# A change to a kernel

A Trainium2 kernel in Tile. Each change is traced through the code before it is run; then its result is given, and at the end why.

## The inputs

From the reference program:

~~~python
kernel_name = 'mk_gnn_preln_d1_gnn_r8_ca77dd'
_drawn_inputs = setup_inputs
def setup_inputs(seed: int=0):
    np.random.seed(seed)
    _w = jnp.asarray
    def _rec_inputs():
        import jax
        import jax.numpy as jnp
        _gk = jax.random.key(seed)
        x = -0.000202 + 1 * jax.random.normal(jax.random.fold_in(_gk, 1), (6250, 128), jnp.float32)
        src = jax.random.randint(jax.random.fold_in(_gk, 2), (200000,), 0, 6250, jnp.int32)
        dst = jnp.minimum((6250 * jax.random.uniform(jax.random.fold_in(_gk, 3), (200000,)) ** 2.0).astype(jnp.int32), 49999)
        _o = jnp.argsort(dst, stable=True)
        src = src[_o]
        dst = dst[_o]
        edge_attr_20 = jax.random.uniform(jax.random.fold_in(_gk, 11), (200000, 20), jnp.float32, 0.0, 1)
        edge_weight1 = jax.random.uniform(jax.random.fold_in(_gk, 13), (200000, 1), jnp.float32, 0.0, 1)
        return (x, src, dst, edge_attr_20, edge_weight1)
    x, src, dst, edge_attr_20, edge_weight1 = _rec_inputs()
    def _L0_gnn_setup():
        import jax, jax.numpy as jnp
        import numpy as np
        N_ATOMS = 6250
        N_PAIRS = 200000
        F = 128
        NF = 128
        RBF = 20
        LOG2 = float(np.log(2.0))
        def shifted_softplus(x):
            return jax.nn.softplus(x) - LOG2
        key = jax.random.key(seed)
        ks = jax.random.split(key, 12)
        inv = lambda n: 1.0 / np.sqrt(n)
        return {'atomic_embedding': jax.random.normal(ks[0], (N_ATOMS, F), jnp.float32), 'pair_indices': jax.random.randint(ks[1], (2, N_PAIRS), 0, N_ATOMS, jnp.int32), 'f_ij': jax.random.uniform(ks[2], (N_PAIRS, RBF), jnp.float32), 'f_ij_cutoff': jax.random.uniform(ks[3], (N_PAIRS, 1), jnp.float32), 'W_in': jax.random.normal(ks[4], (F, NF), jnp.float32) * inv(F), 'W_f1': jax.random.normal(ks[5], (RBF, NF), jnp.float32) * inv(RBF), 'b_f1': jnp.zeros((NF,), jnp.float32), 'W_f2': jax.random.normal(ks[6], (NF, NF), jnp.float32) * inv(NF), 'b_f2': jnp.zeros((NF,), jnp.float32), 'W_o1': jax.random.normal(ks[7], (NF, F), jnp.float32) * inv(NF), 'b_o1': jnp.zeros((F,), jnp.float32), 'W_o2': jax.random.normal(ks[8], (F, F), jnp.float32) * inv(F), 'b_o2': jnp.zeros((F,), jnp.float32)}
    _L0_gnn_all = _L0_gnn_setup()
    _L0_gnn_in = {k: v for k, v in _L0_gnn_all.items() if k in ('W_in', 'W_f1', 'b_f1', 'W_f2', 'b_f2', 'W_o1', 'b_o1', 'W_o2', 'b_o2')}
    del _L0_gnn_all
    return {'x': x, 'src': src, 'dst': dst, 'edge_attr_20': edge_attr_20, 'edge_weight1': edge_weight1, 'L0_gnn_W_in': _L0_gnn_in['W_in'], 'L0_gnn_W_f1': _L0_gnn_in['W_f1'], 'L0_gnn_b_f1': _L0_gnn_in['b_f1'], 'L0_gnn_W_f2': _L0_gnn_in['W_f2'], 'L0_gnn_b_f2': _L0_gnn_in['b_f2'], 'L0_gnn_W_o1': _L0_gnn_in['W_o1'], 'L0_gnn_b_o1': _L0_gnn_in['b_o1'], 'L0_gnn_W_o2': _L0_gnn_in['W_o2'], 'L0_gnn_b_o2': _L0_gnn_in['b_o2']}
def setup_inputs(seed=0):
    import zlib
    import numpy as np
    out = dict(_drawn_inputs(seed))
    spreads = {'L0_gnn_b_f1': (0.0, 0.1),
     'L0_gnn_b_f2': (0.0, 0.1),
     'L0_gnn_b_o1': (0.0, 0.1),
     'L0_gnn_b_o2': (0.0, 0.1)}
    factors = {}
    for name, (base, spread) in spreads.items():
        noise = np.random.default_rng([zlib.crc32(name.encode()), seed]).standard_normal(out[name].shape)
        drawn = base * np.exp(spread * noise) if base else spread * noise
        out[name] = jnp.asarray(drawn.astype(out[name].dtype))
    for name, factor in factors.items():
        out[name] = (out[name] * factor).astype(out[name].dtype)
    return out
~~~

## The kernel

This version passes the check below. Parts that the changes do not touch are left out, as marked.

~~~python
from contextlib import ExitStack
import concourse.bass as bass
import concourse.tile as tile
from concourse import mybir
from concourse._compat import with_exitstack
F32 = mybir.dt.float32
BF16 = mybir.dt.bfloat16
I32 = mybir.dt.int32
I16 = mybir.dt.int16
F16 = mybir.dt.float16
AF = mybir.ActivationFunctionType
ALU = mybir.AluOpType
AX = mybir.AxisListType
PSUM = bass.MemoryType.PSUM
DRAM = bass.MemoryType.DRAM
SP = mybir.EngineType.SP
EPS = 1e-5
P = 128
SC = 1024
SEG = 512
GRP = 16
CAP = 32
OVC = 64
# ... lines 24 to 32 stand in the diff
LEARLY = 8
LLATE = 16
LCAP = 7
PW = 387
MW = 388
PREP_GAP = 9
TAIL_AHEAD = 5
WIN = 21
WSEG = 256
HB = 64
NR = 3 * WIN
NACC = 4
FPARTS = ((0, 3), (3, 2), (5, 1))
CQ = 16
EARLY_N = 256
ZMAX = 60.0
@with_exitstack
def tile_gnn(ctx: ExitStack, tc: tile.TileContext, x, fB, cT, srcT, srcr, dstr, win_, wf1, wf2, bias, bo1c, wo1,
             wo2, consts, ident, cmap, out, n_edges):
    nc = tc.nc
    N = out.shape[0]
    NP = x.shape[0]
    NB, RB, BE = fB.shape
    EP = NB * BE
    KF = 6 * RB
    K1 = KF + 3
    FE = RB * BE // P
    NSC = EP // SC
    HALF = NSC // 2
    spread = big(NSC)
    NCH = -(-n_edges // P)
    NQ = -(-NCH // 4)
    NPT = NP // P
    groups = node_groups(NP)
    tgroups = [(g * 512, min(4, (NP - g * 512) // P)) for g in range(-(-NP // 512))]
    NG = len(groups)
    caps = base_caps(NP, NSC)
    ACC_R = NP + P
    GN = NP // GRP
# ... lines 72 to 78 stand in the diff
    splain = [q for q in range(NQ) if q not in mpi]
    plain = {q: n for n, q in enumerate(splain)}
    NS = len(splain)
    LB, LE = listed(NS) if spread else (0, 0)
    CE = min(128, EP // P) if spread else EP // P
    CB = min(4 * NS + 64, EP // P) if spread else 0
    lend = splain[LE - 1] if LE else 0
    scat = [0] * (NQ + 60)
    for q in splain:
        scat[q + (2 if LB <= plain[q] < LE else 4)] += min(4, NCH - 4 * q)
    NW = (LE - LB) // SW
    LR = P * NW
    wend = [splain[LB + SW * (w + 1) - 1] for w in range(NW)]
    for w in range(NW):
        scat[wend[w] + 16] += 1
    for q in mpq[1::2] + mpq[-1:] * (len(mpq) % 2):
        scat[q + 10] += 1
    RET = max(120, sum(scat) - 64)
    ret_at = min(i for i in range(len(scat)) if sum(scat[:i + 1]) >= RET)
    cp = ctx.enter_context(tc.tile_pool(name="cp", bufs=1))
    dp = ctx.enter_context(tc.tile_pool(name="dp", bufs=1, space=DRAM))
    edge = ctx.enter_context(ExitStack())
    ld = edge.enter_context(tc.tile_pool(name="ld", bufs=3))
    wk = edge.enter_context(tc.tile_pool(name="wk", bufs=2))
    sp_ = edge.enter_context(tc.tile_pool(name="sp", bufs=4))
    ps = edge.enter_context(tc.tile_pool(name="ps", bufs=2, space=PSUM))
    accs = []
    for k in range(NACC):
        a_ = dp.tile([ACC_R + LR, P], F32, name=f"acc{k}")
        accs.append(a_)
    tab = dp.tile([NP * 3, P], BF16, name="tab")
    reld = dp.tile([NSC, SC], BF16, name="reld")
    src16 = dp.tile([NSC, SC], I16, name="src16")
    fsd = dp.tile([NB, 3, RB * BE], BF16, name="fsd")
    dropd = dp.tile([P, EP // P], BF16, name="dropd")
    con = cp.tile([P, 16], F32, name="con")
    fmax = cp.tile([P, NB], F32, name="fmax")
    zcol = cp.tile([P, 4], F32, name="zcol")
    loads = {}
    st = {}
    fst = {}
    idt = cp.tile([P, P], F32, name="idt")
    x_sb = cp.tile([P, NPT, P], F32, name="x_sb")
    win_sb = cp.tile([P, P], F32, name="win_sb")
    w1f = wk.tile([K1, P], F32, tag="a", name="w1f")
    w2 = cp.tile([P, P], F32, name="w2")
    bf = wk.tile([P, P], F32, tag="dg", name="bf", bufs=1)
    bo2b = cp.tile([P, P], F32, name="bo2b")
    bo1_sb = cp.tile([P, 1], F32, name="bo1_sb")
    nbo1 = cp.tile([P, 1], F32, name="nbo1")
    srcT_sb = cp.tile([P, EP // P], I16, name="srcT_sb")
# ... lines 130 to 136 stand in the diff
    tri = cp.tile([P, P], BF16, name="tri")
    onesb = cp.tile([P, P], BF16, name="onesb")
    onesf = cp.tile([P, P], F32, name="onesf")
    thr = cp.tile([P, GRP - 1], F32, name="thr")
    ge = cp.tile([P, 4 * RKQ, GRP + 1], BF16, name="ge")
    dropT = cp.tile([P, EP // P], BF16, name="dropT")
    mos = []
    for i in range(2):
        mo_ = cp.tile([P, PW + 1], BF16, name=f"mo{i}")
        mos.append(mo_)
    rowid = con[:, 0:1]
    wgt = con[:, 1:2]
    wgt2 = con[:, 2:3]
    trash = con[:, 3:4]
    half = con[:, 4:5]
    lane = con[:, 13:14]
    off = con[:, 14:15]
    def zero_piece(eng, k, j, parts=1):
        v = accs[k][:ACC_R].rearrange("(p t) f -> p (t f)", p=P).rearrange("p (r e) -> r p e", r=ZR)
        w = ACC_R // ZR // parts
        for h in range(parts):
            eng.dma_start(v[j][:, h * w:(h + 1) * w], zero[:, :w])
    def zero_list(k, j):
        v = accs[k][ACC_R:].rearrange("(p t) f -> p (t f)", p=P)
        a, b = j * LR // ZL, (j + 1) * LR // ZL
        nc.sync.dma_start(v[:, a:b], zero[:, :b - a])
    def rows(t, o, T):
        n = min(T, 2)
        return t[o:o + T * P, :].rearrange("(h p t) f -> p h (t f)", p=P, t=n)
    def wide(t, T):
        return t.rearrange("p (h t) f -> p h (t f)", t=min(T, 2))
    def nodes(t, o, T):
        return t[:, o:o + T * P].rearrange("f (h p t) -> f h t p", p=P, t=min(T, 2))
    def tiles(t, T):
        return t[:, :T].rearrange("f (h t) p -> f h t p", t=min(T, 2))
    def xt_load(g):
        o, T = groups[g]
        nc.sync.dma_start(wide(x_sb[:, o // P:o // P + T], T), rows(x, o, T))
    pst = {}
    def prep_stat(g):
        o, T = groups[g]
        bn = wk.tile([P, 4, 6], F32, tag="bn", name="bn", bufs=1)
        mv = wk.tile([P, 4, 2], F32, tag="mv", name="mv", bufs=1)
        for t in range(T):
            nc.vector.bn_stats(bn[:, t], x_sb[:, o // P + t])
        for t in range(T):
            nc.vector.bn_aggr(mv[:, t], bn[:, t])
        var = wk.tile([P, 4], F32, tag="var", name="var", bufs=1)
        nc.vector.tensor_scalar(var[:, :T], mv[:, :T, 1], EPS, None, op0=ALU.add)
        pst[g] = {"mv": mv, "var": var}
    def prep_rs0(g):
        T = groups[g][1]
        r0 = wk.tile([P, 4], F32, tag="r0", name="r0", bufs=1)
        nc.scalar.activation(r0[:, :T], pst[g]["var"][:, :T], AF.Ln)
        nc.scalar.activation(r0[:, :T], r0[:, :T], AF.Exp, scale=-0.5)
        pst[g]["r0"] = r0
    def prep_norm(g):
        o, T = groups[g]
        rs = wk.tile([P, 4], F32, tag="rs", name="rs", bufs=1)
        r0 = pst[g]["r0"]
        nc.vector.tensor_tensor(rs[:, :T], r0[:, :T], r0[:, :T], op=ALU.mult)
        nc.vector.tensor_tensor(rs[:, :T], rs[:, :T], pst[g]["var"][:, :T], op=ALU.mult)
        nc.vector.tensor_scalar(rs[:, :T], rs[:, :T], -0.5, 1.5, op0=ALU.mult, op1=ALU.add)
        nc.vector.tensor_tensor(rs[:, :T], rs[:, :T], r0[:, :T], op=ALU.mult)
        xn = wk.tile([P, 2, P], F32, tag="rm", name="xn", bufs=1)
        for t in range(T):
            nc.vector.tensor_scalar(xn[:, t], x_sb[:, o // P + t], pst[g]["mv"][:, t, 0:1], rs[:, t:t + 1],
                                    op0=ALU.subtract, op1=ALU.mult)
        pst[g]["xn"] = xn
    def prep_tp(g):
        T = groups[g][1]
        hps = ps.tile([P, 4, P], F32, tag="B", name="hps", bufs=4)
        for t in range(T):
            nc.tensor.transpose(hps[:, t, :], pst[g]["xn"][:, t, :], idt)
        pst[g]["hps"] = hps
    def prep_relu(g):
        T = groups[g][1]
        h = wk.tile([P, 2, P], F32, tag="h", name="h", bufs=1)
        nc.scalar.activation(h[:, :T], pst[g]["hps"][:, :T], AF.Relu)
        pst[g]["h"] = h
    def prep_mm(g):
        T = groups[g][1]
        xps = ps.tile([P, 4, P], F32, tag="B", name="xps", bufs=4)
# ... lines 220 to 279 left out
        wn = ld.tile([P, 2, P], BF16, tag="wn", name="wn")
# ... lines 281 to 309 left out
    def sb_load(k):
        qs = splain[2 * k:2 * k + 2]
        t_ = ld.tile([P, 2 * SEG], I16, tag="sb", name="sb", bufs=4)
        for j, q in enumerate(qs):
            if j and q == qs[0] + 1 and q % 2:
                continue
            n = 2 if j == 0 and len(qs) > 1 and qs[1] == q + 1 and q % 2 == 0 else 1
# ... lines 317 to 332 left out
    def l_base(w):
        return ACC_R + P * (NW - 1 - w)
# ... lines 335 to 340 left out
    def l_count(g):
        t = ps.tile([P, 512], F32, tag="B", name="lcnt", bufs=4)
# ... lines 343 to 346 left out
        lst["cnt", g] = t
    def l_dup(w, g):
# ... lines 349 to 351 left out
        nc.vector.tensor_scalar(lst["dup", w][:, 16 * g:16 * g + 16], lst.pop(("cnt", gg))[:, :16], wgt2, None,
# ... lines 353 to 363 left out
        t = ps.tile([P, 512], F32, tag="B", name="lpre", bufs=4)
# ... lines 365 to 397 left out
        t = ps.tile([P, 512], F32, tag="B", name="lid", bufs=4)
# ... lines 399 to 411 left out
    def l_start(j):
        mp["L", j] = {"so": idl[:, j:j + 1]}
    def l_dg(j):
        dg = wk.tile([P, P], F32, tag="h", name="ldg", bufs=1)
        nc.scalar.mul(dg, idt, idl[:, j:j + 1])
        mp["L", j]["dg"] = dg
    def l_same(j):
        eq = wk.tile([P, P], F32, tag="rm", name="leq", bufs=1)
        nc.vector.tensor_scalar(eq, mp["L", j].pop("row")[:, :P], idl[:, j:j + 1], None, op0=ALU.is_equal)
        mp["L", j]["eq"] = eq
    def l_sum(j):
        t = ps.tile([P, 512], F32, tag="B", name="lsum", bufs=4)
        for k in range(NACC):
            nc.tensor.matmul(t[:, :P], mp["L", j]["eq"], lst["m", j][:, k], start=(k == 0), stop=(k == NACC - 1))
        nc.tensor.matmul(t[:, P:P + 1], mp["L", j]["eq"], wgt, start=True, stop=True)
        mp["L", j]["sum"] = t
    def l_copy(j):
        s = sp_.tile([P, 132], F32, tag="os", name="os", bufs=4)
        nc.scalar.copy(s[:, :P + 1], mp["L", j].pop("sum")[:, :P + 1])
        mp["L", j]["os"] = s
    def l_ji(j):
        jd = sp_.tile([P, 2], F32, tag="ojd", name="ojd", bufs=3)
        nc.vector.tensor_scalar(jd[:, 0:1], idl[:, j:j + 1], trash, None, op0=ALU.subtract)
        nc.vector.scalar_tensor_tensor(jd[:, 1:2], mp["L", j]["os"][:, P:P + 1], wgt2, jd[:, 0:1], op0=ALU.is_lt,
                                       op1=ALU.mult)
        mp["L", j]["jd"] = jd
# ... lines 438 to 440 left out
        wn = loads[q // 2][2]
# ... lines 442 to 456 left out
    def s2_copy(q):
        xc = wk.tile([P, 4, P], F32, tag="xc", name="xc")
        for c in range(4):
            nc.scalar.mul(xc[:, c, :], st[q]["xg"][:, c, :], late["c", q // CQ][:, 4 * (q % CQ) + c:4 * (q % CQ) + c + 1])
        st[q]["xc"] = xc
    def s2_m(q):
        if q in mpi:
            m = part_new(q)
        elif plainq(q):
            m = ms[plain[q] % 2]
        else:
            m = sp_.tile([P, 4, 132], F32, tag="s", name="s")
        nc.vector.tensor_tensor(m[:, :, :P], st[q]["W"], st[q]["xc"], op=ALU.mult)
        st[q]["m"] = m
    def s3_pe(q):
        if not plainq(q):
            return
        m = st[q]["m"]
        st[q]["p"] = []
        for h in range(2):
            pp = ps.tile([P, 2, 256], F32, tag="B", name="pp", bufs=4)
            for c in range(2):
                k = 2 * h + c
                nc.tensor.matmul(pp[:, c, :129], st[q]["eq"][:, k, :], m[:, k, :129], start=True, stop=True)
            st[q]["p"].append(pp)
    def s3_copy(q, h):
        if not plainq(q):
            return
        if h == 0:
            st[q]["s"] = sp_.tile([P, 4, 132], F32, tag="s", name="s")
        nc.scalar.copy(st[q]["s"][:, 2 * h:2 * h + 2, :129], st[q]["p"][h][:, :, :129])
    def s3_idx(q):
        if not plainq(q):
            return
        s = st[q]["s"]
        jf = sp_.tile([P, 4], F32, tag="jf", name="jf")
        g = plain[q] // 4
        if late.get("jg") != g:
            late["jg"] = g
            late["jd"] = sp_.tile([P, 16], F32, tag="jd", name="jd", bufs=2)
            n16 = min(16, 4 * NS - 16 * g)
            nc.vector.tensor_scalar(late["jd"][:, :n16], srcT_sb[:, 16 * g:16 * g + n16], trash, None,
                                    op0=ALU.subtract)
        k = 4 * (plain[q] % 4)
        jd = late["jd"][:, k:k + 4]
        nc.vector.scalar_tensor_tensor(jf, s[:, :, 128], wgt2, jd, op0=ALU.is_lt, op1=ALU.mult)
        st[q]["jf"] = jf
    def s3_ji(q):
        if not plainq(q):
            return
        ji = sp_.tile([P, 4], I32, tag="ji", name="ji")
        nc.scalar.activation(ji, st[q]["jf"], AF.Identity, bias=trash)
        st[q]["ji"] = ji
    def acc_of(k):
        if k < K1_END:
            return 0
        if k < K2_END:
            return k % 2
        if k < K3_END:
            return k % 3
        if k < RET:
            return k % 4
        return 1 + k % 3
    sc_n = [0]
    def scatter(s, ji, rows=ACC_R):
        k = acc_of(sc_n[0])
        sc_n[0] += 1
        nc.gpsimd.indirect_dma_start(out=accs[k][:rows, :], out_offset=bass.IndirectOffsetOnAxis(ap=ji, axis=0), in_=s,
                                     in_offset=None, compute_op=ALU.add)
    rk = {}
    mp = {}
    def rank_group(r):
        qs = mpq[RKQ * r:RKQ * r + RKQ]
        nc4 = 4 * len(qs)
        srcf = wk.tile([P, 4 * RKQ], F32, tag="srcf", name="srcf", bufs=1)
        o = 4 * (NS + RKQ * r)
        nc.vector.tensor_copy(srcf[:, :nc4], srcT_sb[:, o:o + nc4])
        srcf = srcf[:, :nc4]
        n = [P, nc4, GRP - 1]
        nc.vector.tensor_tensor(ge[:, :nc4, 1:GRP], srcf.unsqueeze(2).to_broadcast(n),
# ... lines 537 to 542 stand in the diff
        nc.vector.scalar_tensor_tensor(loc[:, :nc4], cnt[:, :nc4], float(-GN), srcf, op0=ALU.mult, op1=ALU.add)
        ext = wk.tile([P, 4 * RKQ, 3], BF16, tag="ext", name="ext")
# ... lines 545 to 551 stand in the diff
        o = ps_t.rearrange("p (j c) -> p j c", c=4 * w)
        v = src.rearrange("p (j c) -> p j c", c=4 * w)
        for k in range(1, 4):
            nc.tensor.matmul(o[:, :, k * w:], onesb, v[:, :, :(4 - k) * w], start=False, stop=(k == 3))
    def rank_count(r):
        n = rk[r]["n"]
        t = ps.tile([P, 512], F32, tag="B", name="rkp", bufs=4)
        before_me(t[:, :n * GRP], rk[r]["G"].rearrange("p x g -> p (x g)"), GRP)
        rk[r]["ps"] = t
    def rank_own(r):
        n = rk[r]["n"]
        pr = wk.tile([P, 4 * RKQ, GRP], F32, tag="pr", name="pr", bufs=1)[:, :n]
        nc.vector.tensor_tensor(pr, rk[r]["ps"][:, :n * GRP].rearrange("p (x g) -> p x g", g=GRP), rk[r]["G"],
                                op=ALU.mult)
        rank = wk.tile([P, 4 * RKQ], F32, tag="rank", name="rank", bufs=1)[:, :n]
        nc.vector.tensor_reduce(rank, pr, axis=AX.X, op=ALU.add)
        ov = wk.tile([P, 4 * RKQ], BF16, tag="ov", name="ov", bufs=1)[:, :n]
        nc.vector.tensor_scalar(ov, rank, float(CAP), None, op0=ALU.is_ge)
        rk[r]["rank"], rk[r]["ov"] = rank, ov
    def rank_over(r):
        t = ps.tile([P, 512], F32, tag="B", name="rko", bufs=4)
        before_me(t[:, :rk[r]["n"]], rk[r]["ov"], 1)
        rk[r]["po"] = t
    def rank_slot(r):
        n = rk[r]["n"]
        po = rk[r]["po"][:, :n]
        ov = rk[r]["ov"]
        a = wk.tile([P, 4 * RKQ], F32, tag="ra", name="ra", bufs=1)[:, :n]
        nc.vector.scalar_tensor_tensor(a, rk[r]["cnt"], float(CAP), rk[r]["rank"], op0=ALU.mult, op1=ALU.add)
        t = wk.tile([P, 4 * RKQ], F32, tag="rt", name="rt", bufs=1)
        tn = t[:, :n]
        nc.vector.scalar_tensor_tensor(tn, po, float(GRP * CAP), a, op0=ALU.add, op1=ALU.subtract)
        nc.vector.tensor_tensor(tn, tn, ov, op=ALU.mult)
        nc.vector.tensor_tensor(a, a, tn, op=ALU.add)
        nc.vector.scalar_tensor_tensor(tn, po, float(OVC), ov, op0=ALU.is_ge, op1=ALU.mult)
        pos = wk.tile([P, 4 * RKQ], F32, tag="pos", name="pos")
        nc.vector.scalar_tensor_tensor(pos[:, :n], tn, 4096.0, a, op0=ALU.mult, op1=ALU.add)
        o = 4 * (NS + RKQ * r)
        nc.vector.tensor_copy(dropT[:, o:o + n], tn)
        rk[r] = {"pos": pos, "ext": rk[r]["ext"]}
    def perm_oh(q):
        r, j = divmod(mpi[q], RKQ)
        pm = wk.tile([P, 4, SLOTS], BF16, tag="pm", name="pm")
        for c in range(4):
            nc.vector.tensor_scalar(pm[:, c], iot[:, :SLOTS], rk[r]["pos"][:, 4 * j + c:4 * j + c + 1], None,
                                    op0=ALU.is_equal)
        mp.setdefault(q, {})["pm"] = pm
    def high(t):
        return t.bitcast(BF16)[:, :, 1::2]
    def part_new(q):
        mp.setdefault(q, {})["pt"] = wk.tile([P, 4, PW], F32, tag="pt", name="pt")
        return mp[q]["pt"]
    def part_rem(q, k):
        pt = mp[q]["pt"]
        a = pt[:, :, (k - 1) * P:k * P]
        nc.vector.tensor_tensor(pt[:, :, k * P:(k + 1) * P], a, high(a), op=ALU.subtract)
        if k == 2:
            del st[q]
    def part_ext(q):
        r, j = divmod(mpi[q], RKQ)
        nc.scalar.copy(mp[q]["pt"][:, :, 3 * P:PW], rk[r]["ext"][:, 4 * j:4 * j + 4])
    def permute(q, s):
        t = ps.tile([P, 512], F32, tag="B", name="pq", bufs=4)
        for c in range(4):
            nc.tensor.matmul(t[:, :PW], mp[q]["pm"][:, c, s * P:(s + 1) * P], high(mp[q]["pt"][:, c:c + 1, :PW])[:, 0],
                             start=(c == 0), stop=(c == 3))
        mp[q]["q", s] = t
    def perm_out(q, s):
        mp[q]["ms", s] = wk.tile([P, MW], BF16, tag=f"ms{s}", name="mst", bufs=RND + max(EXTRA, 2 * s))
        nc.scalar.copy(mp[q]["ms", s][:, :PW], mp[q].pop(("q", s))[:, :PW])
    def over_pe(q):
        qs = mpq[mpi[q] // 2 * 2:mpi[q] + 1]
        t = ps.tile([P, 512], F32, tag="B", name="po", bufs=4)
        for c in range(4):
            for h, p in enumerate(qs):
                nc.tensor.matmul(t[h * OVC:(h + 1) * OVC, :PW], mp[p]["pm"][:, c, GRP * CAP:],
                                 high(mp[p]["pt"][:, c:c + 1, :PW])[:, 0], start=(c == 0), stop=(c == 3))
        mp[q]["po"] = t, len(qs) * OVC
    def over_out(q):
        t, n = mp[q].pop("po")
# ... lines 632 to 648 left out
        t = ps.tile([P, 512], F32, tag="B", name="orow", bufs=4)
# ... lines 650 to 656 left out
        t = ps.tile([P, 512], F32, tag="B", name="osum", bufs=4)
# ... lines 658 to 669 left out
    def over_int(q):
# ... lines 671 to 675 left out
    def unit_oh(r, s, h):
        qs = round_quads(mpq, r)
        for q in qs[:len(qs) // 2] if h == 0 else qs[len(qs) // 2:]:
            so = wk.tile([P, GN], BF16, tag="so", name="so", bufs=RND + EXTRA)
# ... lines 680 to 683 left out
    def unit_pe(r, s):
        ts = []
        for g in range(4):
            t = ps.tile([P, 512], F32, tag="B", name="un", bufs=4)
            ts.append(t)
        qs = round_quads(mpq, r)
        for q in qs:
            for k in range(3):
                for g in range(4):
                    v = slice(g * CAP, (g + 1) * CAP)
                    nc.tensor.matmul(ts[g][:, :GN], mp[q]["ms", s][v, k * P:(k + 1) * P], mp[q]["oh"][v],
                                     start=(q == qs[0] and k == 0), stop=(q == qs[-1] and k == 2))
        un[r, s] = ts
    def unit_evac(r, s):
        for g, t in enumerate(un.pop((r, s))):
            o = (4 * s + g) * GN
            v = accT[:, o:o + GN]
# ... lines 701 to 738 left out
    with tc.manual_schedule():
        nc.scalar.preload_act_table_set("natural_log_exp_and_others")
        nc.gpsimd.memset(zero, 0.0)
        for j in range(ZR * 4 // 10):
# ... lines 743 to 765 left out
        ext = cp.tile([HALF, 6], F32, name="ext")
# ... lines 767 to 800 left out
        def rel_ext(k, rel_f):
            nc.vector.tensor_reduce(ext[:, k:k + 1], rel_f, axis=AX.X, op=ALU.max)
            nc.vector.tensor_reduce(ext[:, 3 + k:4 + k], rel_f, axis=AX.X, op=ALU.min)
# ... lines 804 to 827 left out
        for j in range(ZR * 4 // 10, ZR):
            zero_piece(nc.gpsimd, 0, j)
        for j in range(ZR):
# ... lines 831 to 847 left out
        def at(i, point, fn, *a):
            hooks.setdefault((i, point), []).append((fn, a))
# ... lines 850 to 852 left out
        at(1 if spread else 0, "D2", rel_ext, 0, rel0)
        if CE < EP // P:
            w = (CE + 4 * NS) // 2
            for i, a, b in ((9, CE, w), (11, w, 4 * NS), (13, CB, EP // P)):
                at(i, "L", src_cols, a, b)
                at(i + 1, "D2", src_narrow, a, b, nc.vector)
        for b in range(1, -(-NQ // CQ)):
            at(CQ * b - CQ // 2, "L", c_load, b)
# ... lines 861 to 871 left out
        for k in range(2):
            at(k + 1 if spread else 0, "L", half_load, k)
            at(2 * k + 3 if spread else 0, "D2", half_piece, k)
        for j in range(ZR):
            at(Z2[j] if spread else 0, "L", zero_piece, nc.sync, 2, j)
        for j in range(ZR):
            at(Z3[j] if spread else 0, "L", zero_piece, nc.sync, 3, j)
        for g in range(1, NG):
# ... lines 880 to 886 left out
            at(t0 - 3, "L", xt_load, g)
            at(t0 - 1, "D2", prep_stat, g)
            at(t0, "A1", prep_rs0, g)
            at(t0, "D2", prep_norm, g)
            at(t0 + 1, "PE2", prep_tp, g)
            at(t0 + 2, "A0", prep_relu, g)
            at(t0 + 2, "PE2", prep_mm, g)
            at(t0 + 3, "A0", prep_x1, g)
            at(t0 + 3, "DM", prep_rm, g)
            at(t0 + 3, "A2", prep_x2, g)
            at(t0 + 3, "D2", prep_x3, g)
        for b in range(1, NB):
            t0 = 2
            if b > 1:
                t0 = 8 * b - 8
                while (t0 - MP0 + 1) % sum(MPGAPS) not in UOFF:
                    t0 -= 1
                at(max(0, t0 - 6), "L", fb_load, b)
            at(max(t0 - 3, 1), "D2", fb_max, b)
            at(t0, "A1", fb_1, b)
            at(t0, "D2", fb_2, b)
            at(t0 + 1, "A1", fb_3, b)
            at(t0 + 1, "D2", fb_4, b)
# ... lines 910 to 915 left out
            nc.sync.dma_start(wo2_sb, wo2)
        def late_bias():
            nc.vector.tensor_scalar(nbo1, bo1_sb, -1.0, None, op0=ALU.mult)
            bb = wk.tile([P, 1, P], F32, tag="rm", name="bb", bufs=1)
            nc.vector.tensor_copy(bb[:, 0], bo1_sb.to_broadcast([P, P]))
            bps = ps.tile([P, 4, P], F32, tag="B", name="bps", bufs=4)
            nc.tensor.matmul(bps[:, 0], bb[:, 0], wo2_sb, start=True, stop=True)
            late["bps"] = bps
        def late_add():
            nc.vector.tensor_tensor(bo2b, bo2b, late["bps"][:, 0], op=ALU.add)
        def bound_abs():
            t_ = wk.tile([K1, P], F32, tag="h", name="wabs", bufs=1)
            nc.scalar.activation(t_, w1f, AF.Abs)
            v_ = wk.tile([K1, P], F32, tag="rm", name="wsel", bufs=1)
            nc.vector.tensor_copy(v_, con[:K1, 15:16].to_broadcast([K1, P]))
            late["wabs"] = t_, v_
        def bound_sum():
            t_ = ps.tile([P, 512], F32, tag="B", name="gps", bufs=4)
            nc.tensor.matmul(t_[:, :P], late["wabs"][1], late["wabs"][0], start=True, stop=True)
            late["gps"] = t_
        def bound_max():
            nc.vector.tensor_reduce(zcol[:, 0:1], late["gps"][:, :P], axis=AX.X, op=ALU.max)
        def large_own():
            nc.vector.tensor_reduce(zcol[:, 1:2], fmax, axis=AX.X, op=ALU.max)
            nc.vector.scalar_tensor_tensor(zcol[:, 1:2], zcol[:, 1:2], 1.0, zcol[:, 0:1], op0=ALU.max, op1=ALU.mult)
            nc.vector.tensor_scalar(zcol[:, 2:3], zcol[:, 1:2], ZMAX, None, op0=ALU.is_gt)
        def large_any():
            t_ = ps.tile([P, 512], F32, tag="B", name="lps", bufs=4)
            nc.tensor.matmul(t_[:, 0:1], onesf, zcol[:, 2:3], start=True, stop=True)
            late["lps"] = t_
        def large_all():
            nc.vector.tensor_scalar(zcol[:, 3:4], late["lps"][:, 0:1], 0.0, None, op0=ALU.is_gt)
        def r0_load(g):
            o, T = tgroups[g]
            t_ = ld.tile([P, 4, P], F32, tag="fb", name="r0t", bufs=2)
            nc.sync.dma_start(wide(t_[:, :T], T), rows(accs[0], o, T))
            pst["r", g] = t_
        def r0_tp(g):
            T = tgroups[g][1]
            tp = ps.tile([P, 4, P], F32, tag="B", name="rtp", bufs=4)
            for t in range(T):
                nc.tensor.transpose(tp[:, t, :], pst["r", g][:, t, :], idt)
            pst["p", g] = tp
        def r0_add(g):
            o, T = tgroups[g]
            v = nodes(accT, o, T)
            nc.vector.tensor_tensor(v, tiles(pst["p", g], T), v, op=ALU.add)
        def x_bias(t):
            n = min(4, NPT - t)
            v = x_sb[:, t:t + n]
            nc.vector.tensor_tensor(v, v, bo2b.unsqueeze(1).to_broadcast([P, n, P]),
                                    op=ALU.add)
        if spread:
            k = clear(mid + 9, busy, 2)
            at(k - 1, "D2", bound_abs)
            at(k, "PE2", bound_sum)
            at(k + 1, "D0", bound_max)
            k = clear(NQ - 1, busy, 2)
            at(k - 1, "D2", large_own)
            at(k, "PE2", large_any)
            at(k + 1, "D0", large_all)
        else:
            for fn in (bound_abs, bound_sum, bound_max):
                at(0, "D0", fn)
            for fn in (large_own, large_any, large_all):
                at(NQ + 1, "D0", fn)
        at(mid, "L", late_loads)
        at(mid + 6 if spread else 0, "PE2", late_bias)
        at(mid + 7 if spread else 0, "D0", late_add)
        for t in range(0, NPT, 4):
            i = mid + 8 * (t // 4) if spread else 0
            at(min(i + 9, NQ + 1), "D2", x_bias, t)
        r0_at = 0
        for g in range(len(tgroups)):
            i = clear(max(r0_at + 1, ret_at + 5), units)
            r0_at = i
            at(i - 2, "L", r0_load, g)
            at(i, "PE2", r0_tp, g)
            at(i + 1, "D0", r0_add, g)
        for r in range(-(-len(mpq) // RKQ)):
# ... lines 996 to 1001 stand in the diff
            at(k, "PE2", rank_over, r)
            at(k + 1, "D0", rank_slot, r)
        for k in range(1, -(-NS // 2)):
            if not LB <= 2 * k < LE:
                at(max(0, splain[2 * k] - 2), "L", sb_load, k)
        for w in range((LE - LB) // SW):
            for g in range(4):
                n = LB + SW * (w - 1) + 4 * g
                i = splain[n] + 2 if w else 6 + 2 * g
                while w and (i - MP0) % sum(MPGAPS) not in UOFF:
                    i -= 1
                for k in range(2):
                    kk = (LB + SW * w + 4 * g) // 2 + k
                    at(max(0, i + k - 2), "L", sb_load, kk)
                    at(i + k, "DM", l_eq, kk)
                i = clear(i + 2, units)
                at(i, "PE2", l_count, (LB + SW * w) // 4 + g)
                at(i + 1, "D0", l_dup, w, g)
            i += 1
            at(i, "D0", l_scan, w)
            i = clear(i, units)
            at(i, "PE2", l_before, w)
            at(i + 1, "D0", l_index, w)
            assert i + 1 <= splain[LB + SW * w] + 1
            at(i + 2, "D2", l_id, w)
            i = clear(i + 3, units)
            at(i, "PE2", l_place, w)
            at(i + 1, "D0", l_take, w)
            i = clear(wend[w] + 12, units)
            at(i, "L", l_start, w)
            at(i, "A0", l_dg, w)
            at(i, "PE2", over_row, ("L", w))
            at(i + 1, "D0", l_same, w)
            k = clear(i + 1, units)
            at(k - 1, "L", l_load, w)
# ... lines 1037 to 1043 stand in the diff
                for j in range(ZL):
                    at((0, 3, 6, 9)[k] + j + 1, "L", zero_list, k, j)
        for q in mpq:
            at(q + 1, "D2", perm_oh, q)
            at(q + 2, "DR", part_rem, q, 1)
            at(q + 2, "DR", part_rem, q, 2)
            at(q + 2, "A2", part_ext, q)
            if q + 4 in units:
                for s in range(4):
                    at(q + 3, "PE2", permute, q, s)
                for s in range(4):
                    at(q + 3, "PE2", perm_out, q, s)
            else:
                for s in range(4):
                    at(q + 3 + s // 2, "PE2", permute, q, s)
                    at(q + 4 + s // 2, "A0", perm_out, q, s)
            if mpi[q] % 2 or q == mpq[-1]:
                k = mpq[mpi[q] + 1] + 1 if mpi[q] + 1 < len(mpq) else q + 3
                at(k, "PE1", over_pe, q)
                at(k, "PE1", over_out, q)
                at(q + 5, "DM", over_idx, q)
                at(q + 6, "A0", over_dg, q)
                k = clear(q + 6, units)
                at(k, "PE2", over_row, q)
                at(k + 1, "D0", over_eq, q)
                k = clear(q + 8, units)
# ... lines 1070 to 1076 stand in the diff
            for s, k in enumerate(unit_slots(mpq, r)):
                at(k - (1 if (k - MP0) % sum(MPGAPS) == UOFF[1] and k < last else 2), "D2", unit_oh, r, s, 0)
                at(k - 1, "D2", unit_oh, r, s, 1)
                at(k, "PE2", unit_pe, r, s)
                at(k + 1, "D1", unit_evac, r, s)
        banked = (prep_tp, prep_mm, rank_count, rank_over, permute, over_pe, over_row, over_sum, late_bias, r0_tp,
                  l_count, l_sum, l_before, l_place)
        full = {-1: False}
        r0_end = r0_at
        s1_pe(0)
        for i in range(max(NQ + 7, last + 16, r0_end + 2, lend + 24)):
            if i % 2 == 0 and i // 2 + 2 <= (NQ - 1) // 2:
                load_sc(i // 2 + 2)
            run(i, "L")
            run(i, "D0")
            if i < NQ:
                s1_oh(i)
            run(i, "D1")
            if 0 <= i - 1 < NQ:
                s1_eq(i - 1)
            if 0 <= i - 1 < NQ:
                s2_pe_x(i - 1)
                s2_pe_w(i - 1)
            if i + 1 < NQ:
                s1_pe(i + 1)
            if i < NQ:
                s1_exp(i)
                s1_ln(i)
            if 0 <= i - 3 < NQ and not full[i - 1]:
                s3_copy(i - 3, 0)
                s3_copy(i - 3, 1)
            run(i, "A0")
            if 0 <= i - 4 < NQ:
                s3_ji(i - 4)
            run(i, "A1")
            if 0 <= i - 1 < NQ:
                s2_copy(i - 1)
            run(i, "DM")
            if 0 <= i - 1 < NQ:
                s2_m(i - 1)
            if 0 <= i - 3 < NQ:
                s3_idx(i - 3)
            run(i, "DR")
            run(i, "PE1")
            full[i] = sum(fn in banked for fn, _ in hooks.get((i, "PE2"), [])) > 2
            if 0 <= i - 2 < NQ:
                s3_pe(i - 2)
                if full[i]:
                    s3_copy(i - 2, 0)
                    s3_copy(i - 2, 1)
            run(i, "PE2")
            run(i, "A2")
            run(i, "D2")
            if 0 <= i - 4 < NQ and plainq(i - 4):
                s3_scatter(i - 4)
            if 0 <= i - 2 < NQ and i - 2 not in mpi and not plainq(i - 2):
                s3_scatter(i - 2)
            run(i, "S")
        assert not hooks, hooks.keys()
    nc.sync.dma_start(dropd, dropT)
    dmax = cp.tile([P, 1], F32, name="dmax")
    nc.vector.tensor_reduce(dmax, dropT, axis=AX.X, op=ALU.max)
    flagf = cp.tile([HALF, 6], F32, name="flagf")
    nc.vector.tensor_scalar(flagf[:, 0:3], ext[:, 0:3], float(WIN), None, op0=ALU.is_ge)
    nc.vector.tensor_scalar(flagf[:, 3:6], ext[:, 3:6], 0.0, None, op0=ALU.is_lt)
    fps = ps.tile([1, 8], F32, tag="A", name="fps", bufs=4)
    nc.tensor.matmul(fps[:, 0:6], onesc[:HALF], flagf, start=True, stop=True)
    nc.tensor.matmul(fps[:, 6:7], onesc, dmax, start=True, stop=True)
    flag1 = cp.tile([1, 1], F32, name="flag1")
    nc.vector.tensor_reduce(flag1, fps[:, 0:7], axis=AX.X, op=ALU.max)
    nc.vector.tensor_tensor(flag1, flag1, zcol[0:1, 3:4], op=ALU.max)
    flagi = cp.tile([1, 3], I32, name="flagi")
    nc.vector.tensor_scalar(flagi[:, 2:3], flag1, 0.0, None, op0=ALU.is_gt)
    nc.vector.tensor_scalar(flagi[:, 0:1], flag1, 0.0, float(NCH), op0=ALU.is_gt, op1=ALU.mult)
    nc.vector.tensor_copy(flagi[:, 1:2], zcol[0:1, 3:4])
    redo = nc.values_load(flagi[:, 2:3], min_val=0, max_val=1, skip_runtime_bounds_check_because="0 or 1")
    with tc.For_i(0, redo, 1):
        anew = nc.values_load(flagi[:, 1:2], min_val=0, max_val=1, skip_runtime_bounds_check_because="0 or 1")
        with tc.For_i(0, anew, 1):
            nc.vector.memset(accT, 0.0)
            for k in range(1, NACC):
                for j in range(ZR):
# ... lines 1159 to 1215 left out
            pp = ps.tile([P, 132], F32, tag="B", name="fpp", bufs=4)
# ... lines 1217 to 1230 left out
    with tc.manual_schedule():
# ... lines 1232 to 1252 left out
        def t_cp(g):
            o, T = tgroups[g]
            oT = tk.tile([P, 4, P], F32, tag="oT", name="oT")
            nc.vector.tensor_tensor(tiles(oT, T), tiles(tl[g]["tp"], T), nodes(accT, o, T), op=ALU.add)
# ... lines 1257 to 1323 left out
def sorted_quads(nq):
    qs, q = [], MP0
    while q < nq - MPEND:
        qs.append(q)
        q += MPGAPS[(len(qs) - 1) % len(MPGAPS)]
    return qs if len(qs) % RND <= EXTRA else qs[:len(qs) // RND * RND]
def round_quads(qs, r):
    last = len(qs) // RND - 1
    return qs[r * RND:] if r == last else qs[r * RND:(r + 1) * RND]
def unit_slots(qs, r):
    if r == len(qs) // RND - 1:
        return [qs[-1] + 6 + 2 * s for s in range(4)]
    per, end = sum(MPGAPS), qs[RND * r + RND - 1] + 5
    return [i for i in range(end, end + 4 * per) if (i - MP0) % per in UOFF][:4]
# ... lines 1338 to 1341 left out
def unit_its(qs):
    return {i for r in range(len(qs) // RND) for i in unit_slots(qs, r)}
# ... lines 1344 to 1375 left out
    be = 4 * SC
# ... lines 1377 to 1446 left out
~~~

## The check

Each version is built for the chip and then run in the instruction-level simulator with its race detector on. The run must end, and the outputs must be finite and agree with the reference within bounds. A version can fail by a data race, a semaphore race, a deadlock, NaN or inf, wrong values, a read of memory that it has not written, or a refusal by the build. The simulator fills memory that was never written with NaN and refuses most reads of bytes that still belong to an earlier tile. Tile gives a tile its slot at its first write; tiles of one tag take their slots in the order in which the code first writes them, while other ready work may be reordered; a deadlock over slots is found when the kernel is built.

## Change 1, to the kernel above

~~~diff
--- before.py
+++ after.py
@@ -24,9 +24,9 @@
 SLOTS = GRP * CAP + OVC
 MP0 = 8
 MPGAPS = (2, 2, 2, 3)
-MPEND = 0
+MPEND = 1
 RND = 8
-EXTRA = 0
+EXTRA = 2
 RKQ = 8
 UOFF = (2, 6)
 SW = 16
@@ -72,7 +72,7 @@
     ZR = 10 if ACC_R % 10 == 0 else 1
     ZL = 3
     K1_END, K2_END, K3_END = 2, 8, 140
-    Z2, Z3 = [0,0,1,1,2,2,3,3,4,4], [5+2*j for j in range(10)]
+    Z2, Z3 = [0, 0, 1, 1, 2, 2, 3, 3, 4, 4], range(13, 43, 3)
     mpq = sorted_quads(NQ)
     mpi = {q: n for n, q in enumerate(mpq)}
     units = unit_its(mpq)
@@ -130,7 +130,7 @@
     wo1_sb = cp.tile([P, P], F32, name="wo1_sb")
     wo2_sb = cp.tile([P, P], F32, name="wo2_sb")
     accT = cp.tile([P, NP], F32, name="accT")
-    zero = accT[:, :ACC_R // ZR]
+    zero = accT[:, NP - ACC_R // ZR:]
     wgtb = cp.tile([P, 1], BF16, name="wgtb")
     iotw = cp.tile([P, GN // 2 + SLOTS], F16, name="iot")
     iot = iotw[:, GN // 2:]
@@ -537,6 +537,9 @@
                                 thr.unsqueeze(1).to_broadcast(n), op=ALU.is_ge)
         G = wk.tile([P, 4 * RKQ, GRP], BF16, tag="G", name="G", bufs=1)
         nc.vector.tensor_tensor(G[:, :nc4], ge[:, :nc4, :GRP], ge[:, :nc4, 1:], op=ALU.subtract)
+        rk[r] = {"G": G[:, :nc4], "n": nc4, "qs": qs, "srcf": srcf}
+    def rank_local(r):
+        nc4, srcf = rk[r]["n"], rk[r]["srcf"]
         cnt = wk.tile([P, 4 * RKQ], F32, tag="cnt", name="cnt", bufs=1)
         nc.vector.tensor_reduce(cnt[:, :nc4], ge[:, :nc4, 1:GRP], axis=AX.X, op=ALU.add)
         loc = wk.tile([P, 4 * RKQ], F32, tag="loc", name="loc", bufs=1)
@@ -545,7 +548,7 @@
         nc.vector.memset(ext[:, :, 0], 0.0)
         nc.vector.tensor_scalar(ext[:, :nc4, 1], loc[:, :nc4], float(-(GN // 2)), None, op0=ALU.add)
         nc.vector.tensor_copy(ext[:, :nc4, 2], cnt[:, :nc4])
-        rk[r] = {"G": G[:, :nc4], "cnt": cnt[:, :nc4], "ext": ext, "n": nc4, "qs": qs}
+        rk[r]["cnt"], rk[r]["ext"] = cnt[:, :nc4], ext
     def before_me(ps_t, src, w):
         n = src.shape[1]
         nc.tensor.matmul(ps_t, tri, src, start=True, stop=False)
@@ -996,6 +999,7 @@
             i = mpq[RKQ * r]
             i = max(i, 6)
             at(i - 6, "D2", rank_group, r)
+            at(i - 5, "D2", rank_local, r)
             at(i - 5, "PE2", rank_count, r)
             at(i - 4, "D0", rank_own, r)
             k = mpq[RKQ * r] if i == 6 else i - 2
@@ -1037,7 +1041,7 @@
             at(k, "PE2", l_sum, w)
             at(k + 1, "A0", l_copy, w)
             at(k + 1, "DM", l_ji, w)
-            at(k + 1, "A2", over_int, ("L", w))
+            at(k + 2, "A0", over_int, ("L", w))
             at(k + 2, "S", over_scatter, ("L", w))
         if LE:
             for k in range(NACC):
@@ -1070,7 +1074,7 @@
                 at(k, "PE2", over_sum, q)
                 at(k + 1, "A0", over_copy, q)
                 at(k + 1, "DM", over_ji, q)
-                at(k + 1, "A2", over_int, q)
+                at(k + 2, "A0", over_int, q)
                 at(k + 2, "S", over_scatter, q)
         last = mpq[-1]
         for r in range(len(mpq) // RND):
~~~

### Trace

1. Hunks in order.
 - Constants: `MPEND` 0→1, `EXTRA` 0→2. They touch `sorted_quads`, `round_quads`, and the tags `ms0..ms3` and `so`.
 - `Z3` becomes `range(13, 43, 3)`: the iterations in which `accs[3]` is cleared.
 - `zero` moves to the last `ACC_R // ZR` columns of `accT`.
 - `rank_group` is split. `rank_local` takes `cnt`, `loc`, `ext`; `srcf` is carried in `rk[r]`.
 - Hook `at(i - 5, "D2", rank_local, r)`.
 - `over_int` moves from (k+1, "A2") to (k+2, "A0"), for lists and for quads.

2. Quad list. NCH = ceil(200000/128) = 1563 and NQ = 391. `mpq` starts 8, 10, 12, 14, 17, 19, 21, 23, 26. Position 168 is 8+9·42 = 386, then 388, 390. Before: 171 entries, 171 % 8 = 3 > 0, cut to 168. After: q < 390 gives 170 entries, 170 % 8 = 2 ≤ 2, all kept. There are 21 rounds; the last takes `qs[160:]`, ten quads 368..388. NS falls from 223 to 221. Quad 390, with three chunks, stays plain.

3. Do ten quads fit `so`? The last round's slots are 388+6+2s = 394, 396, 398, 400. Five `so` tiles are written at D2 of k-2 and five at D2 of k-1; `unit_pe` reads ten at PE2 of k. The next s writes first at D2 of 394, which `run(i, "D2")` places after `run(i, "PE2")`. Ten are live and `bufs=RND + EXTRA` is ten.

4. Do the `ms` tags hold? Their bufs are now 10, 10, 12, 14. Round 19 (350..365) has end = 370 and slots 370, 374, 379, 383.
 - s=0: no tile of round 20 is written before 370.
 - s=1, freed at 374: quads 368 (at 372) and 370 (at 373) come earlier, 8+2 = 10.
 - s=2, freed at 379: quads 368, 370, 372, 374, so 8+4 = 12.
 - s=3, freed at 383: quads 368, 370, 372, 374, 377, and 379 because 379+4 = 383 is a unit and its `perm_out` runs at 382; 8+6 = 14.
 The last round itself keeps ten live in at least ten slots. `bufs=RND + max(EXTRA, 2 * s)` closes it.

5. Are the last tiles there in time? For 388, 392 is not a unit, so permutes run at 391 and 392 and copies at A0 of 392 and 393. `unit_oh` h=1 for s=0 is at D2 of 393 and `unit_pe` at 394. The last evacuation is at D1 of 401; the loop reaches at least last+16 = 404, exclusive. `over_pe` for 388 is at 391 (q+3), `over_row` at clear(394), which must avoid 394 and 396, and the scatter lands near 399. These fit. The body of `clear` is left out.

6. The partial rank group. Group 21 has `mpq[168:170]`, nc4 = 8. `before_me` with w=16 sees 128 columns, c=64, j=2; with w=1 it sees 8 columns, c=4, j=2. `srcT_sb` columns are 884+672 = 1556..1564, below EP/P = 1568. `perm_oh` uses j = 0, 1, so `pos` columns 0..7, all written. Its hooks sit at 380..385, before `perm_oh` at 387.

7. PSUM at the new end. The "B" tag has four slots and `unit_pe` takes all four. At 394 and after, `s3_pe` has no quad left (392 ≥ NQ), and permutes end at 392. At 391, two permutes and `over_sum` make `full` true, so both `pp` tiles are copied at once. Four `un` tiles are released at D1 of k+1, before any PE work of that iteration. No wait cycle appears in the printed part.

8. `unit_oh` depends on `last`: now 388, so k = 383 takes offset 1 rather than 2. Both halves then run at D2 of 382, in time for 383, as for other slots at `UOFF[1]`.

9. Zero source. NP = 6272, ACC_R = 6400, ZR = 10, width 640; the new columns are 5632..6271. Is it overwritten while still needed? `unit_evac` writes at (4s+g)·392. Columns 5632 and up fall under s=3, g=2 (5488..5879) and g=3 (5880..6271). Round 0 has slots 28, 32, 37, 41, so that write is at D1 of 42. The last `Z3` is 40, at "L". `zero_list` ends by 12. Tile tracks the read by DMA against the later write. With the old columns 0..639 the overwrite would fall at 29; the two changes belong together.

10. Is `accs[3]` cleared before its first add? `K3_END` is 140, so index 143 is the first with k%4 = 3. By iteration 40 about 23 plain quads of four plus a few overflow scatters have been issued, near 100. Index 143 comes well after 40. `Z3` has ten entries for `range(ZR)`.

11. `rank_local`. It reads `ge` and `srcf`, written by `rank_group` one iteration earlier; the next `rank_group` is 18 iterations on, so `bufs=1` is safe. `rank_count` and `rank_own` need only `G` and `n`. Outside `rank_local`, `cnt` is first read in `rank_slot`, after i-5. `ext` is read by `part_ext` from i+2. For r=0, i=8: iterations 2 and 3. `qs` and `n` stay in the dictionary. The ops are ordinary VectorE ops on SBUF.

12. `over_int`. `over_ji` or `l_ji` is at "DM" of k+1; `over_int` at "A0" of k+2; the scatter at "S" of k+2. `run(i, "A0")` precedes `run(i, "S")`. `ojd` has three buffers and lives slightly longer. The body is left out, but the order producer, converter, scatter holds.

13. Return of acc 0. `RET` is the total less 64; `ret_at` is recomputed from the new `splain` and `mpq`. The first `r0_load` is at or after ret_at+3, so an overflow scatter one or two iterations later than `scat` has it is absorbed. `scat` has NQ+60 entries; 388+10 fits.

14. Space. `so` grows by 2·784 bytes and `ms0` by 2·776, together 3120 bytes per partition before padding. The total cannot be formed, as many tiles are left out. The Trainium skill's SBUF page gives about 208 KiB usable.

15. Weighing. No printed line gives a fault. The riskiest access is the late read of `zero` by `zero_piece` up to iteration 40, closed by `unit_evac` for s=3 at 42. What remains is unseen: any scratch use of the high `accT` columns, the size of the pools, and `listed(221)`. The forecast is a pass.

Verdict before the run: it passes the check (chance of passing: 77 in 100).

### Result

The version passed the check. It also gave the right result on a Trainium2 chip.

## Why change 1 passed

A near version deadlocked:

~~~text
DeadlockException: Deadlock detected!
Tile mst_2663 (needed by I-2664, InstTensorCopy from kernel.py::624) is waiting for a slot of tag 'ms0' of pool 'wk' (bufs=8); all of that tag's slots are held by mst_1218, mst_1390, mst_1595, mst_1765, mst_1931, mst_2088, mst_2351, mst_2510.
Tile pq_2684 (needed by I-2685, InstMatmult from kernel.py::619) is waiting for a slot of tag 'B' of pool 'ps' (bufs=4); all of that tag's slots are held by orow_2677, pq_2605, pq_2610, pq_2679.
[cut]
~~~

From that version to this one:

~~~diff
--- before.py
+++ after.py
@@ -24,10 +24,10 @@
 SLOTS = GRP * CAP + OVC
 MP0 = 8
-MPGAPS = (2, 2, 2, 2, 2, 3)
-MPEND = 0
+MPGAPS = (2, 2, 2, 3)
+MPEND = 1
 RND = 8
-EXTRA = 0
+EXTRA = 2
 RKQ = 8
-UOFF = (2, 6, 10)
+UOFF = (2, 6)
 SW = 16
 LEARLY = 8
@@ -73,5 +73,5 @@
     ZL = 3
     K1_END, K2_END, K3_END = 2, 8, 140
-    Z2, Z3 = [0,0,1,1,2,2,3,3,4,4], [5+2*j for j in range(10)]
+    Z2, Z3 = [0, 0, 1, 1, 2, 2, 3, 3, 4, 4], range(13, 43, 3)
     mpq = sorted_quads(NQ)
     mpi = {q: n for n, q in enumerate(mpq)}
@@ -131,5 +131,5 @@
     wo2_sb = cp.tile([P, P], F32, name="wo2_sb")
     accT = cp.tile([P, NP], F32, name="accT")
-    zero = accT[:, :ACC_R // ZR]
+    zero = accT[:, NP - ACC_R // ZR:]
     wgtb = cp.tile([P, 1], BF16, name="wgtb")
     iotw = cp.tile([P, GN // 2 + SLOTS], F16, name="iot")
~~~

The easiest place to break was the `ms0` rotation: a round's eight permuted tiles stay held until `unit_pe(r, 0)`.

Here `MPGAPS = (2, 2, 2, 3)` and `UOFF = (2, 6)` keep eight quads at 18 iterations, two whole periods. Round 0 ends at quad 23. `end` is 28, and (28-8) % 9 = 2, so its s=0 unit runs at 28. The ninth quad, 26, writes its `ms0` tile at A0 of 30, after the release.

The near version's period is 13. Its eighth quad is also 23 and `end` is 28, but (28-8) % 13 = 7, so the first slot is 31. Its ninth quad, 25, needs `ms0` at A0 of 29. With `EXTRA = 0`, `bufs=RND + max(EXTRA, 2 * s)` gives eight slots.

The message shows this: `mst_2663` waits while eight `mst` tiles hold `ms0`, and `pq_2684` waits behind three permute tiles and one `orow` tile in `B`. The round is likely round 0; the message does not name it.

The rule, from the code and the message, is that under `tc.manual_schedule()`, which holds each engine to the written order, no `ms` tile beyond `bufs` may be written before the unit that frees one. Here `EXTRA = 2` also gives the ten-quad last round its ten `ms0` and ten `so` slots. The near cadence with `EXTRA = 2` was not run.

The trace in hindsight. The forecast was right. Step 4 decided it by counting held `ms` tiles against each tag's slots, with step 3 doing so for `so`.

Step 6 is false in one range: "`srcT_sb` columns are 884+672 = 1556..1564". Eight columns from 1556 are 1556..1563, still below 1568.

Steps 5 and 7 rested on the left-out body of `clear`, step 12 on the left-out `over_int`, and step 13 on the unseen overflow scatter body. The result settles step 15's doubts for this run: scratch use of the high `accT` columns, pool space, and `listed(221)`.

To carry over. When quad spacing, unit slots or round size change, compute the iteration of each unit of a round, for every s, and count the tiles of its `ms` tag and of `so` that are held up to it against `bufs`, for an ordinary round and the larger last one.
